# A change to a kernel

A Trainium2 kernel in raw Bass. Each change is traced through the code before it is run; then its result is given, and at the end why.

## The inputs

From the reference program:

~~~python
kernel_name = 'mk_prb_d2_jaxref_r8_40acb0'
~~~

The reference program's inputs, by name, type and shape:

~~~text
L0_attn_x: float32 [4, 512, 128]
L0_attn_W_disp: float32 [128, 256]
L0_attn_W_val: float32 [128, 128]
L0_attn_rel_pos_emb: float32 [64, 16]
L0_attn_W_strain: float32 [16, 16]
L0_attn_W_pos: float32 [16, 16]
L0_attn_W_bond: float32 [16, 1]
L0_attn_W_dmg: float32 [16, 16]
L0_attn_b_dmg: float32 [16]
L0_attn_W_dmg_out: float32 [16, 1]
L0_attn_b_dmg_out: float32 [1]
L0_attn_W_cproj: float32 [128, 128]
L0_ffn_scale: float32 [128]
L0_ffn_gate_w: float32 [16, 128]
L0_ffn_gate_b: float32 [16]
L0_ffn_mlp1_w: float32 [16, 256, 128]
L0_ffn_mlp1_b: float32 [16, 256]
L0_ffn_mlp2_w: float32 [16, 128, 128]
L0_ffn_mlp2_b: float32 [16, 128]
L1_attn_w_qkv: float32 [128, 384]
L1_attn_w_out: float32 [128, 128]
L1_ffn_rw1: float32 [128, 512]
L1_ffn_rb1: float32 [512]
L1_ffn_rw2: float32 [512, 8]
L1_ffn_rb2: float32 [8]
L1_ffn_W1: float32 [8, 128, 512]
L1_ffn_b1: float32 [8, 512]
L1_ffn_W2: float32 [8, 512, 128]
L1_ffn_b2: float32 [8, 128]
~~~

## The kernel

This version passes the check below. Parts that the changes do not touch are left out, as marked.

~~~python
from contextlib import ExitStack
import concourse.bass as bass
# ... lines 3 to 8 stand in the diff
P = 128
B, T, C = 4, 512, 128
NT = T // P
TT = B * NT
H0, BD, HS = 16, 16, 8
WIN = 64
G = 2
HG = H0 // G
PAD = WIN - 1
TP = PAD + T + 1
JQ = WIN // 4
# ... lines 20 to 22 left out
HQ = 4
# ... lines 24 to 29 stand in the diff
PE_ITEMS = (1, 4, 6)
NPE = len(PE_ITEMS)
SCALE1 = float(C) ** -0.5
class Count:
    def __init__(self, sem):
        self.sem, self.n = sem, 0
    def inc(self, instruction, by=1):
        instruction.then_inc(self.sem, by)
        self.n += by
        return self.n
def chain_of(engine, count):
    def link(instruction):
        engine.wait_ge(count.sem, count.inc(instruction))
    return link
def dram_rows(tensor, offset, dims):
    return bass.AP(tensor=tensor.tensor, offset=tensor.offset + offset, ap=dims)
def build(nc, t_in, out):
    ctx = ExitStack()
    with ctx:
        def sb(name, shape, dt=F32, where=ctx):
            return where.enter_context(nc.sbuf_tensor(name, shape, dt))
        def psum(name, shape, where=ctx):
            return where.enter_context(nc.psum_tensor(name, shape, F32))
        def sem(name):
            return ctx.enter_context(nc.semaphore(name))
        ident = sb("ident", [P, P])
        ACC = sb("ACC", [P, TT, C])
# ... lines 57 to 59 left out
        rstd = sb("rstd", [P, TT])
        attT = sb("attT", [P, G, 2, T])
# ... lines 62 to 68 stand in the diff
            second_layer(nc, t_in, out, l1, sb, psum, sem, ident, ACC, nhalf, stats, mv, rstd, carried)
def top_k_route(v, link, scores, route, m8, gt, eq, c0, c1, small, n_exp, k, exp_ready, exp_done):
    n = scores.shape[1]
    for t in range(n):
        last = v.max(m8[:, t, :], scores[:, t, :])
    link(last)
    full = [P, n, n_exp]
# ... lines 76 to 79 left out
    src, dst = eq, c0
    step = 1
# ... lines 82 to 84 left out
        src, dst = dst, (c1 if dst is c0 else c0)
# ... lines 86 to 94 left out
    link(v.tensor_reduce(small[:, 0, :], route[:], AX.X, ALU.add))
    link(v.reciprocal(small[:, 1, :], small[:, 0, :]))
# ... lines 97 to 103 stand in the diff
    w2T = sb("w2T", [P, E0, C], F32, l0)
# ... lines 105 to 113 left out
    DHL = sb("DHL", [P, 2, B, TP], F32R, l0)
    eyes = sb("eyes", [P, 2, P], F32R, l0)
    AD = sb("AD", [P, 2, B, TP], F32, l0)
# ... lines 117 to 124 stand in the diff
        TF = sb("TF", [P, TT, C], F32, su)
        w1r = sb("w1r", [P, E0, C], F32, su)
# ... lines 127 to 149 left out
        gt = sb("gt", [P, TT, E0], F32, su)
# ... lines 151 to 154 left out
        S = [psum(f"su{i}", [P, 512], su) for i in range(8)]
        block = su.enter_context(nc.Block())
# ... lines 157 to 163 stand in the diff
        misc_pe, misc_sb, mlp_pe, mlp_sb = sem("misc_pe"), sem("misc_sb"), sem("mlp_pe"), sem("mlp_sb")
        mzt_pe, mzt_sb, gT_sb, sT_pe = sem("mzt_pe"), sem("mzt_sb"), sem("gT_sb"), sem("sT_pe")
        @block.sync
        def _(sp):
# ... lines 168 to 170 left out
            with nc.allow_non_contiguous_dma(reason="small weights"):
# ... lines 172 to 185 left out
                sp.dma_start(gb[:], dram_rows(t_in["L0_ffn_gate_b"], 0, [[0, P], [1, E0]])).then_inc(d_gate_w, 16)
                sp.dma_start(scl[:], dram_rows(t_in["L0_ffn_scale"], 0, [[1, P], [1, 1]])).then_inc(d_gate_w, 16)
                sp.dma_start(b1r[:], t_in["L0_ffn_mlp1_b"]).then_inc(d_gate_w, 16)
# ... lines 189 to 199 stand in the diff
            link(pool.memset(ident[:], 0.0))
            pool.affine_select(out=ident[:], in_=ident[:], compare_op=ALU.not_equal, fill=1.0, base=0,
                               pattern=[[-1, P]], channel_multiplier=1).then_inc(const_ready, 1)
            pool.memset(nhalf[:], -0.5)
            link(pool.memset(ones8[:], 1.0))
            link(pool.affine_select(out=mask8[:], in_=ones8[:], compare_op=ALU.is_ge, fill=0.0, base=0,
                                    pattern=[[-BD, HG]], channel_multiplier=1))
# ... lines 207 to 220 left out
            for hh in range(4):
                last = pool.memset(lones[:, hh, 8 * hh:8 * hh + 8], 1.0)
            link(last)
# ... lines 224 to 230 stand in the diff
            for b in range(B):
# ... lines 232 to 376 left out
    w1_staged, h_ready, xg_ready, sig_ready, s_ready, y_ready, y_used = (
        sem(n) for n in ("w1_staged", "h_ready", "xg_ready", "sig_ready", "s_ready", "y_ready", "y_used"))
    sd_ready, sd_taken = sem("sd_ready"), sem("sd_taken")
    zm_ready, zt_ready, mx_ready, zs_ready, ex_ready = (sem(n) for n in ("zm_ready", "zt_ready", "mx_ready", "zs_ready", "ex_ready"))
    d_out = [sem("d_skew0"), sem("d_skew1")]
# ... lines 382 to 388 stand in the diff
            xg = sb(f"xg{g}", [P, 2, T], F32, lp)
            t2 = sb(f"t2{g}", [P, 2, T], F32, lp)
            w1s = sb(f"w1s{g}", [P, I0], F32, lp)
            LG = psum(f"LG{g}", [P, 2, 2, T], lp)
            SD = psum(f"SD{g}", [P, 2, T], lp)
            PH = psum(f"PH{g}", [P, T], lp)
            PY = psum(f"PY{g}", [P, 4, C], lp)
# ... lines 396 to 445 left out
                def combine(c, it, u):
                    v.wait_ge(y_ready, u + 1)
                    for i in range(4):
                        a = ACC[:, 4 * c + i, :]
                        ins = v.scalar_tensor_tensor(out=a, in0=PY[:, i, :], scalar=route[:, 4 * c + i, bass.ds(HG * g + it, 1)],
                                                     in1=a, op0=ALU.mult, op1=ALU.add)
                    ins.then_inc(y_used, 1)
# ... lines 453 to 529 left out
            def _(pe):
# ... lines 531 to 591 left out
                strain(1, 0, 0, 32)
# ... lines 593 to 599 stand in the diff
            rc = sb(f"rc{g}", [P, 2, P], F32, sm)
            ZT = psum(f"ZT{g}", [P, JQ, P], sm)
            W = [psum(f"W{g}{i}", [P, 4, P], sm) for i in range(4)]
            block = sm.enter_context(nc.Block())
# ... lines 604 to 625 stand in the diff
                v.tensor_tensor(zh, zh, mz[:], ALU.add).then_inc(zm_ready, 1)
                def weigh(ti):
                    m, par = M0 + ti, ti % 2
                    v.wait_ge(zt_ready, m + 1)
# ... lines 630 to 638 stand in the diff
                        v.wait_ge(band_pe, 8 * (M0 + ti) + i + 1)
                        v.tensor_copy(wtT[:, 4 * i:4 * i + 4, :], W[i % 2][:]).then_inc(band_dve, 1)
                def divide(ti):
# ... lines 642 to 644 left out
                    v.wait_ge(rc_ready, m + 1)
# ... lines 646 to 653 stand in the diff
                divide(1)
# ... lines 655 to 658 left out
            def _(act):
# ... lines 660 to 666 stand in the diff
                        act.copy(AD[:, i // 4, i % 4, PAD:PAD + T], W[i % 2][:].rearrange("p n t -> p (n t)")).then_inc(ad_sb, 1)
                def gather(ti):
                    m = M0 + ti
                    act.wait_ge(vw_pe, m + 1)
                    act.wait_ge(vp_zero, g + 1)
                    act.wait_ge(nd_pe, m)
                    for hh in range(4):
                        ins = act.copy(vp[:, :, hh:HG:4, 8 * hh:8 * hh + 8],
                                       W[2][:].rearrange("p a c -> p (a c)").rearrange("p (n h e) -> p n h e", n=8, e=HS)[:, :, hh:HG:4, :])
                    ins.then_inc(vw_sb, 1)
                    for i in range(0, 8, 2):
                        act.wait_ge(band_pe, 8 * m + i + 1)
                        act.copy(wtT[:, 4 * i:4 * i + 4, :], W[i % 2][:]).then_inc(band_act, 1)
                weigh(0)
# ... lines 681 to 688 stand in the diff
                gather(3)
            @block.tensor
            def _(pe):
                def weigh(ti):
                    m = M0 + ti
                    pe.wait_ge(zs_ready, m)
                    for q in range(JQ):
                        mm = pe.transpose(ZT[:, q, :], Z[:, q, P * ti:P * ti + P], ident[:])
# ... lines 697 to 746 left out
                weigh(3)
# ... lines 748 to 757 stand in the diff
    VA = sb("VA", [P, NT, H1, 32], F32, l1)
    NX = sb("NX", [P, NT, HQ, 4, 32], F32, l1)
    wq = sb("wq", [P, HQ, 4, 4, 8], F32, l1)
    wk = sb("wk", [P, HQ, 4, 4, 8], F32, l1)
# ... lines 762 to 767 stand in the diff
    zcol = sb("zcol", [P, 1], F32, l1)
    sel = sb("sel", [P, P], F32, l1)
    outd = out.rearrange("b t c -> (b t) c").rearrange("(n p) c -> p n c", p=P)
    d_w = [sem(f"l1_w{i}") for i in range(3)]
# ... lines 772 to 787 stand in the diff
        small = sb("small1", [P, 2, TT], F32, su)
        gateT = sb("gateT", [E1, TT, P], F32, su)
# ... lines 790 to 802 stand in the diff
        gt_pe, gt_sb, b2_pe, b2_sb = sem("gt_pe"), sem("gt_sb"), sem("b2_pe1"), sem("b2_sb1")
        @block.sync
        def _(sp):
            with nc.allow_non_contiguous_dma(reason="small weights"):
                sp.dma_start(wqkv[:], t_in["L1_attn_w_qkv"].rearrange("k (s n) -> k s n", s=3)).then_inc(d_w[0], 16)
                sp.dma_start(wv[:], t_in["L1_attn_w_qkv"][:, 2 * C:3 * C]).then_inc(d_w[0], 16)
                sp.dma_start(rw1[:], t_in["L1_ffn_rw1"]).then_inc(d_w[0], 16)
                sp.dma_start(rb1r[:], t_in["L1_ffn_rb1"].rearrange("(a p) -> a p", p=P)).then_inc(d_w[0], 16)
# ... lines 811 to 824 stand in the diff
            link = chain_of(pool, s_pool)
            pool.memset(wo[:], 0.0)
# ... lines 827 to 833 stand in the diff
                link(pool.tensor_scalar(rstd[:, r], mv[:, r, 1], EPS, 1.0, ALU.add, ALU.mult))
# ... lines 835 to 864 left out
        def _(v):
# ... lines 866 to 883 left out
            normalised(B - 1)
# ... lines 885 to 894 stand in the diff
                                 rb2[:].unsqueeze(1).unsqueeze(1).to_broadcast([P, B, NT, E1]), ALU.add))
            top_k_route(v, link, sc, gate, m8, gt, eq, c0, c1, small, E1, K1, exp_ready, exp_done).then_inc(gate_ready, 1)
# ... lines 897 to 922 left out
            def turn(b):
                pe.wait_ge(xn_ready, b + 1)
                for i in range(NT):
                    last = pe.transpose(S[b][:, P * i:P * i + P], XN[:, NT * b + i, :], ident[:])
                last.then_inc(xT_pe, 1)
# ... lines 928 to 980 left out
                last.then_inc(b2_pe, 1)
# ... lines 982 to 996 stand in the diff
    tasks = ["q0", "q1", "k0", "k1", "v"] + [f"s{p}.{t}" for p in range(HP) for t in range(NT)] + ["t0", "t1"]
# ... lines 998 to 1003 left out
    assert USES % 2 == 0
# ... lines 1005 to 1015 stand in the diff
        return USES * b + use[name] + 1
    def may_fill(b, name):
# ... lines 1018 to 1068 stand in the diff
                mm = pe.matmul(bank[:, n, :], w[:, 2 * int(name[1]) + n].rearrange("p h s d -> p (h s d)"), XB[:], start=True, stop=True)
            mm.then_inc(filled, 1)
        def scores(b, p, kind, t):
            q = p // 2
            rows, cols = (QS, KS) if kind == "s" else (KS, QS)
            bank = fill(b, f"{kind}{p}.{t}")
            for n in range(2):
                r = 64 * (p % 2) + 32 * n
                mm = pe.matmul(bank[:, n, :], rows[r:r + 32, q, P * t:P * t + P], cols[r:r + 32, q, :], start=True, stop=True)
            mm.then_inc(filled, 1)
        def values(b, q, t):
            if t == 0:
                for i in range(NT - 2, NT):
                    pe.wait_ge(freed[slot_of(f"e{2 * q + 1}.{i}")], is_emptied(b, f"e{2 * q + 1}.{i}"))
                pe.wait_ge(nd_copied, HQ * b + q + 1)
            for hh in range(4):
                mm = pe.matmul(PN[32 * hh:32 * hh + 32, :], VA[:, t, 4 * q + hh, :], EX[:, q % 2, hh, t, :],
                               start=(t == 0), stop=(t == NT - 1))
            if t == NT - 1:
                mm.then_inc(nd_ready, 1)
        def sums(b, q):
            bank = fill(b, f"d{q}")
# ... lines 1091 to 1116 stand in the diff
                for n in range(2):
# ... lines 1118 to 1145 stand in the diff
                for q in range(HQ):
                    mm = pe.matmul(bank[:, 0, P * i:P * i + P], AT[:, q, P * i:P * i + P], wo[:, q, :],
                                   start=(q == 0), stop=(q == HQ - 1))
# ... lines 1149 to 1161 stand in the diff
            bias = zcol[:, 0:1] if name[0] == "q" else onesrow[:, 0:1]
            act.activation(dst, SS[:, slot_of(name), :, :], ACT.Identity, bias=bias).then_inc(hi_ready, 1)
        def exps(b, p, t):
            name = f"e{p}.{t}"
            hh = 2 * (p % 2)
            act.wait_ge(filled, is_filled(b, name))
            act.activation(EX[:, p // 2 % 2, hh:hh + 2, t, :], SS[:, slot_of(name), :, :], ACT.Exp, scale=SCALE1
                           ).then_inc(freed[slot_of(name)], 1)
        def copy_nd(b, q):
            act.wait_ge(nd_ready, HQ * b + q + 1)
# ... lines 1172 to 1202 stand in the diff
            v.wait_ge(hi_ready, 4 * b + use[name] + 1)
# ... lines 1204 to 1206 left out
        def maxima(b, p, t):
            name = f"s{p}.{t}"
            hh = 2 * (p % 2)
# ... lines 1210 to 1243 stand in the diff
            m = MX[:].rearrange("p t q h -> p (t q) h")
# ... lines 1245 to 1247 left out
            v.scalar_tensor_tensor(out=nx[:, :, :, 25], in0=m, scalar=-1.0, in1=nx[:, :, :, 24], op0=ALU.mult,
                                   op1=ALU.subtract).then_inc(nx_ready, 1)
# ... lines 1250 to 1266 stand in the diff
    import numpy as np
# ... lines 1268 to 1278 left out
~~~

## The check

Each version is built for the chip and then run in the instruction-level simulator with its race detector on. The run must end, and the outputs must be finite and agree with the reference within bounds. A version can fail by a data race, a semaphore race, a deadlock, NaN or inf, wrong values, a read of memory that it has not written, or a refusal by the build. The simulator fills memory that was never written with NaN and refuses most reads of bytes that still belong to an earlier tile.

## Change 1, to the kernel above

~~~diff
--- before.py
+++ after.py
@@ -3,6 +3,8 @@
 from concourse import mybir
 F32 = mybir.dt.float32
 F32R = mybir.dt.float32r
+I32 = mybir.dt.int32
+U32 = mybir.dt.uint32
 ALU = mybir.AluOpType
 ACT = mybir.ActivationFunctionType
 AX = mybir.AxisListType
@@ -24,6 +26,10 @@
 HP = H1 // 2
 E1, K1, FF = 8, 2, 512
 FQ = FF // P
+TILES = B * T * K1 // P + E1 - 1
+GROUPS = -(-TILES // 4)
+ROWS = 4 * GROUPS * P
+AHEAD = 3
 EPS = 1e-5
 MASKED = -3.0e38
 RING = 4
@@ -62,7 +68,8 @@
         wcp = sb("wcp", [P, G, C])
         route = sb("route", [P, TT, E0])
         b2r = sb("b2r", [E0, C])
-        carried = (attT, wcp, route, b2r)
+        d_zero = sem("d_zero")
+        carried = (attT, wcp, route, b2r, d_zero, [])
         with ExitStack() as l0:
             first_layer(nc, t_in, l0, sb, psum, sem, ident, ACC, nhalf, stats, mv, rstd, carried)
         with ExitStack() as l1:
@@ -97,7 +104,7 @@
     return v.tensor_tensor(route[:], route[:], small[:, 1, :].unsqueeze(2).to_broadcast(full), ALU.mult)
 def first_layer(nc, t_in, l0, sb, psum, sem, ident, ACC, nhalf, stats, mv, rstd, carried):
     x = t_in["L0_attn_x"].rearrange("b t c -> (b t) c").rearrange("(n p) c -> p n c", p=P)
-    attT, wcp, route, b2r = carried
+    attT, wcp, route, b2r, d_zero, _ = carried
     xnT = sb("xnT", [P, B, TP], F32, l0)
     tT = sb("tT", [P, B, T], F32, l0)
     w1T = sb("w1T", [P, E0, I0], F32, l0)
@@ -117,8 +124,10 @@
     Z = sb("Z", [P, JQ, T], F32, l0)
     d_x = [sem(f"d_x{b}") for b in range(B)]
     ad_pe, ad_sb, dh_ready, dl_ready = sem("ad_pe"), sem("ad_sb"), sem("dh_ready"), sem("dl_ready")
-    d_attn_w, d_gate_w, d_mlp_w, d_band0 = sem("d_attn_w"), sem("d_gate_w"), sem("d_mlp_w"), sem("d_band0")
-    band = nc.dram_tensor("band", [2, 2, 32, 64, P], F32, kind="Internal").ap()
+    d_attn_w, d_gate_w, d_mlp_w = sem("d_attn_w"), sem("d_gate_w"), sem("d_mlp_w")
+    xs = nc.dram_tensor("xs", [ROWS, C], F32, kind="Internal").ap()
+    carried[-1].append(xs)
+    band = nc.dram_tensor("band", [2, P, 32 * P], F32, kind="Internal").ap()
     with ExitStack() as su:
         X = sb("X", [P, TT, C], F32, su)
         XN = sb("XN", [P, TT, C], F32, su)
@@ -157,7 +166,7 @@
         s_pool, s_dve = Count(sem("su_pool")), Count(sem("su_dve"))
         mv_ready, rstd_ready, ss_ready, r2_ready = (sem(n) for n in ("mv_ready", "rstd_ready", "ss_ready", "r2_ready"))
         const_ready, xn_ready, tf_ready = sem("const_ready"), sem("xn_ready"), sem("tf_ready")
-        blk_ready, zero_ready, mt_ready = sem("blk_ready"), sem("zero_ready"), sem("mt_ready")
+        blk_ready, z_zero, mt_ready = sem("blk_ready"), sem("z_zero"), sem("mt_ready")
         xnT_pe, tT_pe, xnT_sb, tT_sb = sem("xnT_pe"), sem("tT_pe"), sem("xnT_sb"), sem("tT_sb")
         wt_pe, wt_sb, wad_pe, wad_sb = sem("wt_pe"), sem("wt_sb"), sem("wad_pe"), sem("wad_sb")
         gate_pe, exp_ready, exp_done = sem("gate_pe"), sem("exp_ready"), sem("exp_done")
@@ -189,11 +198,12 @@
                 sp.dma_start(w1r[:], dram_rows(t_in["L0_ffn_mlp1_w"], 0, [[2 * C, I0], [2 * I0 * C, E0], [1, C]])).then_inc(d_mlp_w, 16)
                 sp.dma_start(w2r[:], t_in["L0_ffn_mlp2_w"].rearrange("e h i -> h e i")).then_inc(d_mlp_w, 16)
                 sp.dma_start(b2r[:], t_in["L0_ffn_mlp2_b"]).then_inc(d_mlp_w, 16)
-            sp.wait_ge(zero_ready, 1)
-            flat = band.rearrange("a k n r s -> (a k n r s)").rearrange("(p f) -> p f", p=P)
+            sp.wait_ge(z_zero, 1)
+            flat = xs.rearrange("(p n) c -> p (n c)", p=P)
+            span = GROUPS * 4 * C // 4
             for i in range(4):
-                sp.dma_start(flat[:, 2048 * i:2048 * i + 2048], Z[:, 0:4, :].rearrange("p q t -> p (q t)")).then_inc(d_band0, 16)
-            sp.wait_ge(d_band0, 64)
+                sp.dma_start(flat[:, span * i:span * i + span], Z[:, 0:4, :].rearrange("p q t -> p (q t)")[:, 0:span]).then_inc(d_zero, 16)
+            sp.wait_ge(d_zero, 64)
         @block.gpsimd
         def _(pool):
             link = chain_of(pool, s_pool)
@@ -224,7 +234,7 @@
             pool.memset(AD[:, :, :, 0:PAD], 0.0)
             pool.memset(AD[:, :, :, PAD + T:TP], 0.0)
             pool.memset(xnT[:, :, 0:PAD], 0.0)
-            pool.memset(xnT[:, :, PAD + T:TP], 0.0).then_inc(zero_ready, 1)
+            pool.memset(xnT[:, :, PAD + T:TP], 0.0).then_inc(z_zero, 1)
         @block.vector
         def _(v):
             link = chain_of(v, s_dve)
@@ -382,7 +392,7 @@
     d_in = [sem("d_band_in0"), sem("d_band_in1")]
     band_pe, band_act, band_dve, vw_pe, vw_sb, nd_pe, rc_ready, att_ready = (
         sem(n) for n in ("band_pe", "band_act", "band_dve", "vw_pe", "vw_sb", "nd_pe", "rc_ready", "att_ready"))
-    vp_zero = sem("vp_zero")
+    vp_zero, pad_zero = sem("vp_zero"), sem("pad_zero")
     for g in range(G):
         with ExitStack() as lp:
             ring = sb(f"ring{g}", [P, RING, 2, B, T], F32, lp)
@@ -593,7 +603,7 @@
                 runs(pe, body)
         with ExitStack() as sm:
             vp = sb(f"vp{g}", [P, 8, HG, 32], F32, sm)
-            zs = sb(f"zs{g}", [P, 2, 32, JQ, 4], F32, sm)
+            zs = sb(f"zs{g}", [P, 32, 2 * WIN], F32, sm)
             wide = sb(f"wide{g}", [P, 2, 32, P], F32, sm)
             wtT = sb(f"wtT{g}", [P, 32, P], F32, sm)
             mx = sb(f"mx{g}", [P, 2, 32], F32, sm)
@@ -604,22 +614,24 @@
             M0 = NT * g
             @block.gpsimd
             def _(pool):
+                pool.memset(zs[:, :, WIN:], 0.0).then_inc(pad_zero, 1)
                 pool.memset(vp[:], 0.0).then_inc(vp_zero, 1)
             @block.sync
             def _(sp):
                 for ti in range(NT):
                     m, par = M0 + ti, ti % 2
+                    if ti == 0:
+                        sp.wait_ge(pad_zero, g + 1)
                     sp.wait_ge(ex_ready, m + 1)
                     if ti >= 2:
                         sp.wait_ge(d_in[par], 32 * (m // 2))
-                    for k in range(2):
-                        dst = dram_rows(band, (par * 2 + k) * 32 * 64 * P, [[P + 1, 64], [64 * P, 32], [1, WIN]])
-                        sp.dma_start(dst, zs[64 * k:64 * k + 64, par].rearrange("r n q j -> r n (q j)")).then_inc(d_out[par], 16)
-                    sp.wait_ge(d_out[par], 32 * (m // 2 + 1))
+                    sp.dma_start(band[par], zs[:].rearrange("r n s -> r (n s)")).then_inc(d_out[par], 16)
+                    sp.wait_ge(d_out[par], 16 * (m // 2 + 1))
                     if ti >= 2:
                         sp.wait_ge(band_pe, 8 * (m - 1))
                     for k in range(2):
-                        sp.dma_start(wide[64 * k:64 * k + 64, par], band[par, k].rearrange("n r s -> r n s")).then_inc(d_in[par], 16)
+                        rows = dram_rows(band, (par * 2 + k) * 64 * 32 * P, [[32 * P - 1, 64], [1, 32 * P]])
+                        sp.dma_start(wide[64 * k:64 * k + 64, par].rearrange("r n s -> r (n s)"), rows).then_inc(d_in[par], 16)
             @block.vector
             def _(v):
                 zh = Z[:, :, 0:WIN]
@@ -630,9 +642,9 @@
                     zt = ZT[:].rearrange("p q (n j) -> p n q j", j=4)
                     v.tensor_reduce(mx[:, par], zt, AX.XY, ALU.max).then_inc(mx_ready, 1)
                     v.wait_ge(mx_ready, m + 1)
-                    if ti >= 2:
-                        v.wait_ge(d_out[par], 32 * (m // 2))
-                    v.tensor_tensor(zs[:, par], zt, mx[:, par].unsqueeze(2).unsqueeze(3).to_broadcast([P, 32, JQ, 4]),
+                    if ti >= 1:
+                        v.wait_ge(d_out[1 - par], 16 * ((m - 1) // 2 + 1))
+                    v.tensor_tensor(zs[:, :, 0:WIN].rearrange("p n (q j) -> p n q j", j=4), zt, mx[:, par].unsqueeze(2).unsqueeze(3).to_broadcast([P, 32, JQ, 4]),
                                     ALU.subtract).then_inc(zs_ready, 1)
                 def turn(ti):
                     for i in range(1, 8, 2):
@@ -646,8 +658,8 @@
                     v.tensor_tensor(attT[:, g, :, P * ti:P * ti + P], W[3][:, 2:4, :], rc[:], ALU.mult).then_inc(att_ready, 1)
                 weigh(0)
                 weigh(1)
+                turn(0)
                 weigh(2)
-                turn(0)
                 divide(0)
                 turn(1)
                 weigh(3)
@@ -660,7 +672,7 @@
                 def weigh(ti):
                     m, par = M0 + ti, ti % 2
                     act.wait_ge(zs_ready, m + 1)
-                    act.activation(zs[:, par], zs[:, par], ACT.Exp).then_inc(ex_ready, 1)
+                    act.activation(zs[:, :, 0:WIN], zs[:, :, 0:WIN], ACT.Exp).then_inc(ex_ready, 1)
                 def next_ad():
                     for i in range(8):
                         act.wait_ge(ad_pe, 8 + i + 1)
@@ -681,8 +693,8 @@
                 weigh(1)
                 if g < G - 1:
                     next_ad()
+                gather(0)
                 weigh(2)
-                gather(0)
                 gather(1)
                 weigh(3)
                 gather(2)
@@ -748,10 +760,9 @@
                 for ti in range(1, NT):
                     gather(ti)
 def second_layer(nc, t_in, out, l1, sb, psum, sem, ident, ACC, nhalf, stats, mv, rstd, carried):
-    attT, wcp, route, b2r = carried
+    attT, wcp, route, b2r, d_zero, (xs,) = carried
+    ys = nc.dram_tensor("ys", [ROWS, C], F32, kind="Internal").ap()
     xT = sb("xT", [P, B, T], F32, l1)
-    W1 = sb("W1", [P, 2, E1, FF], F32R, l1)
-    W2 = sb("W2", [P, E1, FQ, C], F32, l1)
     b1c = sb("b1c", [P, E1, FQ], F32, l1)
     rb1c = sb("rb1c", [P, FQ], F32, l1)
     rw2 = sb("rw2", [P, FQ, 32], F32, l1)
@@ -762,6 +773,23 @@
     wv = sb("wv", [P, C], F32, l1)
     wo = sb("wo", [P, HQ, C], F32, l1)
     gate = sb("gate", [P, TT, E1], F32, l1)
+    gt = sb("gt1", [P, TT, E1], F32, l1)
+    XN = sb("XN2", [P, TT, C], F32, l1)
+    low = sb("low1", [P, P], F32, l1)
+    ones = sb("ones1", [P, P], F32, l1)
+    steps = sb("steps", [P, ROWS // P], F32, l1)
+    cum = sb("cum1", [P, 2, TT, E1], F32, l1)
+    place = sb("place", [P, TT, E1], F32, l1)
+    pick1 = sb("pick1", [P, 2, TT, E1], F32, l1)
+    above = sb("above", [P, E1, TT], F32, l1)
+    ends = sb("ends", [P, 2, E1], F32, l1)
+    held = sb("held", [P, 2, E1], F32, l1)
+    owner = sb("owner", [P, ROWS // P, E1], F32, l1)
+    ownerf = sb("ownerf", [P, ROWS // P], F32, l1)
+    owneri = sb("owneri", [P, ROWS // P], I32, l1)
+    slotf = sb("slotf", [P, K1, TT], F32, l1)
+    sloti = sb("sloti", [P, K1, TT], U32, l1)
+    gates = sb("gates", [P, K1, TT], F32, l1)
     b2r1 = sb("b2r1", [E1, C], F32, l1)
     neglo = sb("neglo", [P, 2], F32, l1)
     onesrow = sb("onesrow", [P, 1], F32, l1)
@@ -772,16 +800,13 @@
     ms_ready = sem("ms_ready")
     with ExitStack() as su:
         rw1 = sb("rw1", [P, FF], F32, su)
-        W1f = sb("W1f", [P, E1, FF], F32, su)
         wqkv = sb("wqkv", [P, 3, C], F32, su)
-        XN = sb("XN2", [P, TT, C], F32, su)
         b1r = sb("b1r1", [E1 * FQ, P], F32, su)
         rb1r = sb("rb1r", [FQ, P], F32, su)
         rb2 = sb("rb2", [P, E1], F32, su)
         HR = sb("HR", [P, FQ, B, T], F32, su)
         sc = sb("sc", [P, TT, E1], F32, su)
         m8 = sb("m81", [P, TT, 8], F32, su)
-        gt = sb("gt1", [P, TT, E1], F32, su)
         eq = sb("eq1", [P, TT, E1], F32, su)
         c0 = sb("c01", [P, TT, E1], F32, su)
         c1 = sb("c11", [P, TT, E1], F32, su)
@@ -790,13 +815,11 @@
         picked = sb("picked", [P, 2, 4], F32, su)
         routeT = sb("routeT", [E0, TT, P], F32, su)
         scT = sb("scT", [P, T], F32, su)
-        ones = sb("ones1", [P, P], F32, su)
         S = [psum(f"sv{i}", [P, 512], su) for i in range(8)]
         block = su.enter_context(nc.Block())
         s_pool, s_dve = Count(sem("sv_pool")), Count(sem("sv_dve"))
         mv_ready, rstd_ready, xn_ready = sem("mv_ready1"), sem("rstd_ready1"), sem("xn_ready1")
         w_zero, w_ready, xT_pe, xT_sb = sem("w_zero"), sem("w_ready"), sem("xT_pe"), sem("xT_sb")
-        w1_high = sem("w1_high")
         b_pe, b_sb, hr_pe, hr_sb, sc_pe = sem("b_pe"), sem("b_sb"), sem("hr_pe"), sem("hr_sb"), sem("sc_pe")
         exp_ready, exp_done, gate_ready = sem("exp_ready1"), sem("exp_done1"), sem("gate_ready")
         rt_pe, rt_sb, cp_pe, sT_sb, sT_pe = (sem(n) for n in ("rt_pe", "rt_sb", "cp_pe", "sT_sb1", "sT_pe1"))
@@ -811,14 +834,11 @@
                 sp.dma_start(rb2[:], dram_rows(t_in["L1_ffn_rb2"], 0, [[0, P], [1, E1]])).then_inc(d_w[0], 16)
                 sp.dma_start(b1r[:], t_in["L1_ffn_b1"].rearrange("e (a p) -> (e a) p", p=P)).then_inc(d_w[0], 16)
                 sp.dma_start(b2r1[:], t_in["L1_ffn_b2"]).then_inc(d_w[0], 16)
-                sp.dma_start(W1f[:], t_in["L1_ffn_W1"].rearrange("e k f -> k e f")).then_inc(d_w[1], 16)
-                sp.dma_start(W2[:], t_in["L1_ffn_W2"].rearrange("e (a p) c -> p e a c", p=P)).then_inc(d_w[1], 16)
                 sp.wait_ge(w_zero, 1)
                 sp.dma_start(rw2[:, :, 0:E1], t_in["L1_ffn_rw2"].rearrange("(a p) e -> p a e", p=P)).then_inc(d_w[2], 16)
                 wout = t_in["L1_attn_w_out"].rearrange("(q h e) n -> h e q n", q=HQ, e=HD)
                 for hh in range(4):
                     sp.dma_start(wo[32 * hh:32 * hh + HD, :, :], wout[hh]).then_inc(d_w[2], 16)
-            sp.wait_ge(d_w[1], 32)
             sp.wait_ge(d_w[2], 80)
         @block.gpsimd
         def _(pool):
@@ -827,7 +847,9 @@
             pool.memset(rw2[:], 0.0).then_inc(w_zero, 1)
             pool.memset(wq[:], 0.0)
             pool.memset(wk[:], 0.0)
+            pool.iota(steps[:], pattern=[[1, ROWS // P]], base=0, channel_multiplier=0, allow_small_or_imprecise_dtypes=True)
             link(pool.memset(ones[:], 1.0))
+            link(pool.affine_select(out=low[:], in_=ones[:], compare_op=ALU.is_gt, fill=0.0, base=0, pattern=[[1, P]], channel_multiplier=-1))
             for b in range(B):
                 r = slice(NT * b, NT * b + NT)
                 pool.wait_ge(mv_ready, b + 1)
@@ -885,10 +907,6 @@
             v.wait_ge(b_pe, 1)
             v.tensor_copy(b1c[:].rearrange("p e a -> p (e a)"), S[1][:, 0:E1 * FQ])
             v.tensor_copy(rb1c[:], S[1][:, 64:64 + FQ]).then_inc(b_sb, 1)
-            v.wait_ge(d_w[1], 32)
-            v.tensor_copy(W1[:, 0], W1f[:]).then_inc(w1_high, 1)
-            v.wait_ge(w1_high, 1)
-            v.tensor_tensor(W1[:, 1], W1f[:], W1[:, 0].bitcast(F32), ALU.subtract)
             v.wait_ge(sT_pe, 1)
             link(v.tensor_tensor(sc[:].rearrange("p (b i) e -> p b i e", b=B),
                                  S[0][:, :].rearrange("p (i b e) -> p b i e", i=NT, b=B)[:, :, :, 0:E1],
@@ -982,15 +1000,20 @@
     KS = sb("KS", [P, HQ, T], F32R, l1)
     QS = sb("QS", [P, HQ, T], F32R, l1)
     XB = sb("XB", [P, T], F32, l1)
-    XP = sb("XP", [P, 2, T], F32R, l1)
     MX = sb("MX", [P, NT, HQ, 4], F32, l1)
     EX = sb("EX", [P, 2, 4, NT, T], F32, l1)
     hi = EX[:, 1, 0:2, 0:2, :]
     ND = sb("ND", [P, 2, T], F32, l1)
     AT = attT[:].rearrange("p g b t -> p (g b) t")
-    HB = sb("HB", [P, 2, FQ, T], F32, l1)
+    HB = sb("HB", [P, 2, FQ, P], F32, l1)
+    w1s = sb("w1s", [P, AHEAD, FF], F32, l1)
+    w2s = sb("w2s", [P, AHEAD, FQ, C], F32, l1)
+    xl = sb("xl", [P, 2, 4, C], F32, l1)
+    xsT = sb("xsT", [P, 2, 4, P], F32, l1)
+    yo = sb("yo", [P, 2, 4, C], F32, l1)
+    yg = (XN, xT[:].rearrange("p b (n c) -> p (b n) c", c=C))
     SS = psum("SS", [P, 2, 2, T], l1)
-    PHh = psum("PHh", [P, 2, T], l1)
+    PHh = psum("PHh", [P, 2, 4, P], l1)
     PYy = psum("PYy", [P, 4, C], l1)
     PN = psum("PN", [P, T], l1)
     block = l1.enter_context(nc.Block())
@@ -1005,11 +1028,14 @@
     use = {name: n for n, name in enumerate(tasks)}
     filled = sem("slot_filled")
     freed = [sem("slot0_freed"), sem("slot1_freed")]
-    xp_high, xp_ready = sem("xp_high"), sem("xp_ready")
     xb_ready, hi_ready, nx_hi, nx_ready = (sem(n) for n in ("xb_ready", "hi_ready", "nx_hi", "nx_ready"))
     nd_ready, nd_copied, at_ready = (sem(n) for n in ("nd_ready1", "nd_copied", "at_ready"))
-    h_ready, h_relu, y_ready, y_used, d_done = (sem(n) for n in ("h_ready1", "h_relu", "y_ready1", "y_used1", "d_done"))
-    UH, UE = E1 * FQ, E1
+    counts_pe, slots_ready, table_ready = sem("counts_pe"), sem("slots_ready"), sem("table_ready")
+    d_scatter, d_gather, d_done = sem("d_scatter"), [sem(f"d_gather{b}") for b in range(B)], sem("d_done")
+    d_w1, d_w2 = [sem(f"d_w1_{n}") for n in range(AHEAD)], [sem(f"d_w2_{n}") for n in range(AHEAD)]
+    d_xl, d_yo = [sem("d_xl0"), sem("d_xl1")], [sem("d_yo0"), sem("d_yo1")]
+    ph_ready, ph_done, y_pe, y_out, combined = (sem(n) for n in ("ph_ready", "ph_done", "y_pe", "y_out", "combined"))
+    s_disp = Count(sem("s_disp"))
     def slot_of(name):
         return use[name] % 2
     def is_filled(b, name):
@@ -1018,51 +1044,118 @@
         return (USES // 2) * b + use[name] // 2 + 1
     def is_emptied(b, name):
         return may_fill(b, name) + 1
-    blocks = [("h", 0)]
-    for e in range(1, E1):
-        blocks += [("h", e), ("y", e - 1)]
-    blocks += [("y", E1 - 1)]
-    def pieces(first, end):
-        return [(*blocks[n // 4], n % 4) for n in range(first, end)]
-    def after_scores(p, t):
-        return 12 + NT * p + t, 13 + NT * p + t
-    share = [(48, 52), (52, 56), (56, 60), (60, 62)]
+    pieces = []
+    for tile in range(TILES):
+        if tile % 4 == 0:
+            pieces.append(("x", tile // 4))
+        pieces.append(("h", tile))
+        if tile >= 1:
+            pieces.append(("y", tile - 1))
+    pieces.append(("y", TILES - 1))
+    bank_use = {piece: n for n, piece in enumerate(x for x in pieces if x[0] != "y")}
+    tiles_of = [min(4, TILES - 4 * n) for n in range(GROUPS)]
+    taken, parts = 0, {}
+    for b in range(1, B):
+        for phase in ("s", "e"):
+            for n in range(HP * NT):
+                if phase == "s":
+                    one = (n % 4 != 3) if b < B - 1 else (n % 2 == 0)
+                else:
+                    one = b < B - 1 and n % 8 in (1, 4, 6)
+                k = 1 if one and taken < len(pieces) else 0
+                parts[b, phase, n] = pieces[taken:taken + k]
+                taken += k
+    assert taken == len(pieces)
+    def part(b, phase, n):
+        return parts.get((b, phase, n), [])
     @block.sync
     def _(sp):
-        with sp.Fori(0, B) as b:
+        def load(n):
+            if n >= 2:
+                sp.wait_ge(ph_ready, bank_use["x", n - 2] + 1)
+            sp.dma_start(xl[:, n % 2, :, :], xs[4 * P * n:4 * P * n + 4 * P, :].rearrange("(n p) c -> p n c", p=P)).then_inc(d_xl[n % 2], 16)
+        def store(n):
+            sp.wait_ge(y_out, n + 1)
+            sp.dma_start(ys[4 * P * n:4 * P * n + 4 * P, :].rearrange("(n p) c -> p n c", p=P), yo[:, n % 2, :, :]).then_inc(d_yo[n % 2], 16)
+        def weights(n):
+            s = n % AHEAD
+            e = sp.value_load(owneri[0:1, n:n + 1], min_val=0, max_val=E1 - 1)
+            if n >= AHEAD:
+                sp.wait_ge(ph_ready, bank_use["h", n - AHEAD] + 1)
+            sp.dma_start(w1s[:, s, :], t_in["L1_ffn_W1"][bass.ds(e, 1), :, :].rearrange("o k f -> k (o f)")).then_inc(d_w1[s], 16)
+            if n >= AHEAD:
+                sp.wait_ge(y_pe, n - AHEAD + 1)
+            sp.dma_start(w2s[:, s, :, :], t_in["L1_ffn_W2"][bass.ds(e, 1), :, :].rearrange("o (a p) c -> p (o a) c", p=P)).then_inc(d_w2[s], 16)
+        sp.wait_ge(table_ready, 1)
+        for n in range(AHEAD):
+            weights(n)
+        sp.wait_ge(d_scatter, 16 * TT * K1)
+        load(0)
+        load(1)
+        for kind, n in pieces:
+            if kind == "x" and n + 2 < GROUPS:
+                load(n + 2)
+            if kind == "y":
+                if n + AHEAD < TILES:
+                    weights(n + AHEAD)
+                if n == TILES - 1 or n % 4 == 3:
+                    store(n // 4)
+        for b in range(B):
             sp.wait_ge(freed[slot_of("o")], is_emptied(b, "o"))
-            sp.dma_start(outd[:, bass.ds(NT * b, NT), :], ACC[:, bass.ds(NT * b, NT), :]).then_inc(d_done, 16)
+            sp.wait_ge(combined, b + 1)
+            sp.dma_start(outd[:, NT * b:NT * b + NT, :], ACC[:, NT * b:NT * b + NT, :]).then_inc(d_done, 16)
         sp.wait_ge(d_done, 16 * B)
     @block.gpsimd
     def _(pool):
         pool.sem_inc(freed[0], 1)
         pool.sem_inc(freed[1], 1)
-        pool.sem_inc(h_relu, 2)
-        pool.sem_inc(y_ready, 2)
-        pool.sem_inc(y_used, 1)
         pool.sem_inc(nd_copied, 1)
         pool.sem_inc(at_ready, 2)
+        pool.wait_ge(slots_ready, 1)
+        for t in range(TT):
+            for k in range(K1):
+                pool.indirect_dma_start(xs[:, :], bass.IndirectOffsetOnAxis(ap=sloti[:, k, t:t + 1], axis=0), XN[:, t, :], None,
+                                        bounds_check=ROWS - 1, oob_is_err=True).then_inc(d_scatter, 16)
+        for n in range(2):
+            pool.wait_ge(d_yo[n], 16 * ((GROUPS + 1 - n) // 2))
+        pool.wait_ge(xb_ready, B)
+        for t in range(TT):
+            for k in range(K1):
+                pool.indirect_dma_start(yg[k][:, t, :], None, ys[:, :], bass.IndirectOffsetOnAxis(ap=sloti[:, k, t:t + 1], axis=0),
+                                        bounds_check=ROWS - 1, oob_is_err=True).then_inc(d_gather[t // NT], 16)
     @block.tensor
     def _(pe):
         def fill(b, name):
             pe.wait_ge(freed[slot_of(name)], may_fill(b, name))
             return SS[:, slot_of(name), :, :]
-        def experts(b, first, end):
-            for kind, e, n in pieces(first, end):
-                if kind == "h":
-                    pe.wait_ge(h_relu, UH * b + FQ * e + n + 1)
-                    for k, (wp, xp) in enumerate(((0, 0), (0, 1), (1, 0))):
-                        mm = pe.matmul(PHh[:, n % 2, :], W1[:, wp, e, P * n:P * n + P], XP[:, xp, :], start=(k == 0), stop=(k == 2))
-                    mm.then_inc(h_ready, 1)
+        def experts(todo):
+            for kind, n in todo:
+                if kind == "y":
+                    g = n // 4
+                    pe.wait_ge(ph_done, bank_use["h", n] + 1)
+                    pe.wait_ge(d_w2[n % AHEAD], 16 * (n // AHEAD + 1))
+                    if n % 4 == 0 and g:
+                        pe.wait_ge(y_out, g)
+                    for a in range(FQ):
+                        mm = pe.matmul(PYy[:, n % 4, :], HB[:, n % 2, a, :], w2s[:, n % AHEAD, a, :],
+                                       start=(a == 0), stop=(a == FQ - 1))
+                    mm.then_inc(y_pe, 1)
                     continue
-                if n == 0:
-                    pe.wait_ge(h_relu, UH * b + FQ * e + FQ + 2)
-                    pe.wait_ge(y_used, UE * b + e + 1)
+                s = bank_use[kind, n]
+                if s >= 2:
+                    pe.wait_ge(ph_done, s - 1)
+                if kind == "x":
+                    pe.wait_ge(d_xl[n % 2], 16 * (n // 2 + 1))
+                    for i in range(4):
+                        mm = pe.transpose(PHh[:, s % 2, i, :], xl[:, n % 2, i, :], ident[:])
+                    mm.then_inc(ph_ready, 1)
+                    continue
+                pe.wait_ge(ph_done, bank_use["x", n // 4] + 1)
+                pe.wait_ge(d_w1[n % AHEAD], 16 * (n // AHEAD + 1))
                 for a in range(FQ):
-                    mm = pe.matmul(PYy[:, n, :], HB[:, e % 2, a, P * n:P * n + P], W2[:, e, a, :],
-                                   start=(a == 0), stop=(a == FQ - 1))
-                if n == NT - 1:
-                    mm.then_inc(y_ready, 1)
+                    mm = pe.matmul(PHh[:, s % 2, a, :], w1s[:, n % AHEAD, P * a:P * a + P],
+                                   xsT[:, n // 4 % 2, n % 4, :], start=True, stop=True)
+                mm.then_inc(ph_ready, 1)
         def project(b, w, name):
             bank = fill(b, name)
             for n in range(2):
@@ -1091,26 +1184,25 @@
             pe.wait_ge(nd_copied, HQ * b + q + 2)
             pe.matmul(bank[:, 0, :], sel[:], ND[:, q % 2, :], start=True, stop=True).then_inc(filled, 1)
         pe.wait_ge(ms_ready, 2)
-        with pe.Fori(0, B) as b:
+        counted = gt[:].rearrange("p t e -> p (t e)")
+        pe.matmul(PHh[:, 0, 0, :], low[:], counted, start=True, stop=True)
+        pe.matmul(PHh[:, 1, 0, :], ones[:], counted, start=True, stop=True).then_inc(counts_pe, 1)
+        for b in range(B):
             pe.wait_ge(xb_ready, b + 1)
             project(b, wq, "q0")
             project(b, wq, "q1")
-            pe.wait_ge(xp_ready, b + 1)
-            experts(b, 0, 4)
             project(b, wk, "k0")
             project(b, wk, "k1")
             bank = fill(b, "v")
             for i in range(NT):
                 mm = pe.matmul(bank[:, 0, P * i:P * i + P], XB[:, P * i:P * i + P], wv[:], start=True, stop=True)
             mm.then_inc(filled, 1)
-            experts(b, 4, 12)
             for k in ("k0", "k1"):
                 pe.wait_ge(freed[slot_of(k)], is_emptied(b, k))
             for p in range(HP):
                 for t in range(NT):
                     scores(b, p, "s", t)
-                    experts(b, *after_scores(p, t))
-            experts(b, 44, 46)
+                    experts(part(b, "s", NT * p + t))
             pe.wait_ge(nx_ready, b + 1)
             for i in range(2):
                 bank = fill(b, f"t{i}")
@@ -1118,28 +1210,20 @@
                     for t in range(NT):
                         mm = pe.transpose(bank[:, n, P * t:P * t + P], NX[:, t, 2 * i + n].rearrange("p h r -> p (h r)"), ident[:])
                 mm.then_inc(filled, 1)
-            experts(b, 46, 48)
             for i in range(2):
                 pe.wait_ge(freed[slot_of(f"t{i}")], is_emptied(b, f"t{i}"))
             for q in range(HQ):
-                for hh in range(4):
-                    p, t = 2 * q + hh // 2, 2 * (hh % 2)
+                for n in range(2 * NT):
+                    p, t = 2 * q + n // NT, n % NT
                     scores(b, p, "e", t)
-                    if q == 0:
-                        experts(b, share[0][0] + hh, share[0][0] + hh + 1)
-                    else:
-                        values(b, q - 1, hh)
-                    scores(b, p, "e", t + 1)
+                    if q >= 1 and n % 2 == 0:
+                        values(b, q - 1, n // 2)
+                    experts(part(b, "e", 2 * NT * q + n))
                 if q >= 1:
-                    first, end = share[q]
-                    experts(b, first, (first + end) // 2)
                     sums(b, q - 1)
-                    experts(b, (first + end) // 2, end)
             for t in range(NT):
                 values(b, HQ - 1, t)
-            experts(b, 62, 63)
             sums(b, HQ - 1)
-            experts(b, 63, 64)
             pe.wait_ge(at_ready, HQ * b + HQ + 2)
             bank = fill(b, "o")
             for i in range(NT):
@@ -1149,13 +1233,25 @@
             mm.then_inc(filled, 1)
     @block.scalar
     def _(act):
-        def experts(b, first, end):
-            for kind, e, n in pieces(first, end):
-                if kind == "h":
-                    if n == 0:
-                        act.wait_ge(y_ready, UE * b + e + 1)
-                    act.wait_ge(h_ready, UH * b + FQ * e + n + 1)
-                    act.activation(HB[:, e % 2, n, :], PHh[:, n % 2, :], ACT.Relu, bias=b1c[:, e, n:n + 1]).then_inc(h_relu, 1)
+        def experts(todo):
+            for kind, n in todo:
+                if kind == "y":
+                    continue
+                s = bank_use[kind, n]
+                if kind == "x":
+                    act.wait_ge(ph_ready, s + 1)
+                    act.copy(xsT[:, n % 2], PHh[:, s % 2]).then_inc(ph_done, 1)
+                    continue
+                if n == 0:
+                    act.wait_ge(table_ready, 1)
+                e = act.value_load(owneri[0:1, n:n + 1], min_val=0, max_val=E1 - 1)
+                act.wait_ge(ph_ready, s + 1)
+                if n >= 2:
+                    act.wait_ge(y_pe, n - 1)
+                for a in range(FQ):
+                    ins = act.activation(HB[:, n % 2, a, :], PHh[:, s % 2, a, :], ACT.Relu,
+                                         bias=b1c[:, bass.ds(e, 1), a:a + 1].rearrange("p o a -> p (o a)"))
+                ins.then_inc(ph_done, 1)
         def high_part(b, name):
             act.wait_ge(filled, is_filled(b, name))
             dst = hi[:, slot_of(name)].bitcast(F32R)
@@ -1172,31 +1268,73 @@
             act.wait_ge(at_ready, HQ * b + q + 1)
             act.copy(ND[:, q % 2, :], PN[:]).then_inc(nd_copied, 1)
         act.wait_ge(ms_ready, 2)
-        with act.Fori(0, B) as b:
+        for b in range(B):
             high_part(b, "q0")
             high_part(b, "q1")
-            experts(b, 0, 4)
             high_part(b, "k0")
             high_part(b, "k1")
             act.wait_ge(filled, is_filled(b, "v"))
             act.copy(VA[:, :, :, 0:HD], SS[:, slot_of("v"), 0, :].rearrange("p (t h e) -> p t h e", t=NT, e=HD)
                      ).then_inc(freed[slot_of("v")], 1)
-            experts(b, 4, 48)
+            for n in range(HP * NT):
+                experts(part(b, "s", n))
             for q in range(HQ):
                 if q >= 2:
                     act.wait_ge(nd_ready, HQ * b + q - 1)
-                for hh in range(4):
-                    p, t = 2 * q + hh // 2, 2 * (hh % 2)
-                    exps(b, p, t)
-                    exps(b, p, t + 1)
-                    if q == 0:
-                        experts(b, share[0][0] + hh, share[0][0] + hh + 1)
+                for n in range(2 * NT):
+                    exps(b, 2 * q + n // NT, n % NT)
+                    experts(part(b, "e", 2 * NT * q + n))
                 if q >= 1:
                     copy_nd(b, q - 1)
-                    experts(b, *share[q])
             copy_nd(b, HQ - 1)
     @block.vector
     def _(v):
+        link = chain_of(v, s_disp)
+        def dispatch():
+            tot = PHh[:, 1, 0, :].rearrange("p (t e) -> p t e", t=TT)
+            before = PHh[:, 0, 0, :].rearrange("p (t e) -> p t e", t=TT)
+            full = [P, TT, E1]
+            v.wait_ge(counts_pe, 1)
+            link(v.tensor_copy(pick1[:, 0], tot))
+            src, step = pick1[:, 0], 1
+            for n in range(4):
+                dst = cum[:, n % 2]
+                v.tensor_copy(dst[:, 0:step, :], src[:, 0:step, :])
+                link(v.tensor_tensor(dst[:, step:, :], src[:, step:, :], src[:, :TT - step, :], ALU.add))
+                src, step = dst, 2 * step
+            total = cum[:, 1, TT - 1, :]
+            v.tensor_tensor(cum[:, 0], cum[:, 1], tot, ALU.subtract)
+            link(v.scalar_tensor_tensor(out=above[:], in0=steps[:, 0:TT].unsqueeze(1).to_broadcast([P, E1, TT]), scalar=float(P),
+                                        in1=total.unsqueeze(2).to_broadcast([P, E1, TT]), op0=ALU.mult, op1=ALU.is_lt))
+            v.tensor_tensor(place[:], cum[:, 0], before, ALU.add)
+            link(v.tensor_reduce(held[:, 0, :], above[:], AX.X, ALU.add))
+            src, step = held[:, 0], 1
+            for n in range(3):
+                dst = ends[:, n % 2]
+                v.tensor_copy(dst[:, 0:step], src[:, 0:step])
+                link(v.tensor_tensor(dst[:, step:], src[:, step:], src[:, :E1 - step], ALU.add))
+                src, step = dst, 2 * step
+            last = ends[:, 0, :]
+            tiles = ROWS // P
+            v.tensor_tensor(owner[:], last.unsqueeze(1).to_broadcast([P, tiles, E1]), steps[:].unsqueeze(2).to_broadcast([P, tiles, E1]), ALU.is_le)
+            link(v.tensor_tensor(held[:, 1, :], last, held[:, 0, :], ALU.subtract))
+            v.tensor_reduce(ownerf[:], owner[:], AX.X, ALU.add)
+            link(v.scalar_tensor_tensor(out=place[:], in0=held[:, 1, :].unsqueeze(1).to_broadcast(full), scalar=float(P), in1=place[:],
+                                        op0=ALU.mult, op1=ALU.add))
+            v.tensor_scalar(owneri[:], ownerf[:], float(E1 - 1), None, ALU.min).then_inc(table_ready, 1)
+            src, step = gt, 1
+            for n in range(3):
+                dst = pick1[:, n % 2]
+                v.tensor_copy(dst[:, :, 0:step], src[:, :, 0:step])
+                link(v.tensor_tensor(dst[:, :, step:], src[:, :, step:], src[:, :, :E1 - step], ALU.add))
+                src, step = dst, 2 * step
+            for k in range(K1):
+                link(v.scalar_tensor_tensor(out=pick1[:, 1], in0=pick1[:, 0], scalar=float(k + 1), in1=gt[:], op0=ALU.is_equal, op1=ALU.mult))
+                v.tensor_tensor(cum[:, 0], pick1[:, 1], place[:], ALU.mult)
+                link(v.tensor_tensor(cum[:, 1], pick1[:, 1], gate[:], ALU.mult))
+                v.tensor_reduce(slotf[:, k, :], cum[:, 0], AX.X, ALU.add)
+                link(v.tensor_reduce(gates[:, k, :], cum[:, 1], AX.X, ALU.add))
+            v.tensor_copy(sloti[:], slotf[:]).then_inc(slots_ready, 1)
         def low_part(b, name, dst):
             s = slot_of(name)
             i = int(name[1])
@@ -1210,34 +1348,39 @@
             v.wait_ge(filled, is_filled(b, name))
             v.tensor_reduce(MX[:, t, p // 2, hh:hh + 2], SS[:, slot_of(name), :, :], AX.X, ALU.max
                             ).then_inc(freed[slot_of(name)], 1)
-        def experts(b, first, end):
-            for kind, e, n in pieces(first, end):
-                if kind == "y" and n == NT - 1:
-                    v.wait_ge(y_ready, UE * b + e + 3)
-                    for i in range(NT):
-                        a = ACC[:, bass.ds(NT * b + i, 1), :].rearrange("p o c -> p (o c)")
-                        ins = v.scalar_tensor_tensor(out=a, in0=PYy[:, i, :], scalar=gate[:, bass.ds(NT * b + i, 1), e],
-                                                     in1=a, op0=ALU.mult, op1=ALU.add)
-                    ins.then_inc(y_used, 1)
+        def experts(todo):
+            for kind, n in todo:
+                g, w = n // 4, tiles_of[n // 4] if kind == "y" else 0
+                if kind == "y" and n % 4 == w - 1:
+                    v.wait_ge(y_pe, n + 1)
+                    if g >= 2:
+                        v.wait_ge(d_yo[g % 2], 16 * (g // 2))
+                    v.tensor_copy(yo[:, g % 2, 0:w, :], PYy[:, 0:w, :]).then_inc(y_out, 1)
         def normalise(b, q):
             slot = slot_of(f"d{q}")
             v.wait_ge(filled, is_filled(b, f"d{q}"))
             v.reciprocal(AT[:, q, :], SS[:, slot, 0, :]).then_inc(freed[slot], 1)
             v.wait_ge(freed[slot], is_emptied(b, f"d{q}"))
             v.tensor_tensor(AT[:, q, :], ND[:, q % 2, :], AT[:, q, :], ALU.mult).then_inc(at_ready, 1)
-        with v.Fori(0, B) as b:
-            xb = xT[:, bass.ds(b, 1), :].rearrange("p o t -> p (o t)")
-            v.tensor_copy(XB[:], xb).then_inc(xb_ready, 1)
-            v.tensor_copy(XP[:, 0, :], xb).then_inc(xp_high, 1)
-            v.wait_ge(xp_high, b + 1)
-            v.tensor_tensor(XP[:, 1, :], xb, XP[:, 0, :].bitcast(F32), ALU.subtract).then_inc(xp_ready, 1)
+        def combine(b):
+            v.wait_ge(d_gather[b], 16 * NT * K1)
+            if b < B - 1:
+                v.wait_ge(freed[slot_of("o")], is_emptied(b, "o"))
+            for k in range(K1):
+                if k:
+                    link(ins)
+                for t in range(NT * b, NT * b + NT):
+                    a = ACC[:, t, :]
+                    ins = v.scalar_tensor_tensor(out=a, in0=yg[k][:, t, :], scalar=gates[:, k, t:t + 1], in1=a, op0=ALU.mult, op1=ALU.add)
+            ins.then_inc(combined, 1)
+        for b in range(B):
+            v.tensor_copy(XB[:], xT[:, b, :]).then_inc(xb_ready, 1)
             for name, dst in (("q0", QS), ("q1", QS), ("k0", KS), ("k1", KS)):
                 low_part(b, name, dst)
-            experts(b, 4, 12)
             for p in range(HP):
                 for t in range(NT):
                     maxima(b, p, t)
-                    experts(b, *after_scores(p, t))
+                    experts(part(b, "s", NT * p + t))
             for t in range(NT - 2, NT):
                 name = f"s{HP - 1}.{t}"
                 v.wait_ge(freed[slot_of(name)], is_emptied(b, name))
@@ -1250,17 +1393,25 @@
             for i in range(2):
                 name = f"t{i}"
                 v.wait_ge(filled, is_filled(b, name))
-                part = QS[:, 2 * i:2 * i + 2, :]
-                v.tensor_tensor(part, part.bitcast(F32), SS[:, slot_of(name), :, :], ALU.add).then_inc(freed[slot_of(name)], 1)
-            experts(b, 44, 52)
-            for q in range(1, HQ):
-                normalise(b, q - 1)
-                experts(b, *share[q])
+                part_q = QS[:, 2 * i:2 * i + 2, :]
+                v.tensor_tensor(part_q, part_q.bitcast(F32), SS[:, slot_of(name), :, :], ALU.add).then_inc(freed[slot_of(name)], 1)
+            if b == 0:
+                dispatch()
+            for q in range(HQ):
+                for n in range(2 * NT):
+                    experts(part(b, "e", 2 * NT * q + n))
+                if q >= 1:
+                    normalise(b, q - 1)
+                    if b == B - 1 and q >= 2:
+                        combine(q - 2)
             normalise(b, HQ - 1)
-            experts(b, 62, 64)
+            if b == B - 1:
+                combine(2)
+                combine(3)
             v.wait_ge(filled, is_filled(b, "o"))
-            v.wait_ge(y_used, UE * b + UE + 1)
-            a = ACC[:, bass.ds(NT * b, NT), :].rearrange("p t c -> p (t c)")
+            if b == B - 1:
+                v.wait_ge(combined, B)
+            a = ACC[:, NT * b:NT * b + NT, :].rearrange("p t c -> p (t c)")
             v.tensor_tensor(a, a, SS[:, slot_of("o"), 0, :], ALU.add).then_inc(freed[slot_of("o")], 1)
 _OUT = ((B, T, C), "float32")
 def kernel(**inputs):
~~~

### Trace

1. Diff in order.
- New I32/U32. Constants: TILES = 4·512·2/128+7 = 39, GROUPS = 10, ROWS = 5120, AHEAD = 3.
- `carried` gains `d_zero` and a list that passes DRAM `xs`. `band` becomes [2,128,4096].
- `zero_ready` is renamed `z_zero`. Z now zeroes `xs` instead of `band`.
- Skew: `zs` becomes one [P,32,128] buffer with a zero pad and `pad_zero`. One plain store, two skewed loads, new `d_out` counts, and `turn(0)`/`gather(0)` move before `weigh(2)`.
- Second layer: W1, W2, W1f and XP leave. gt, XN and ones move to `l1`. Dispatch tables, w1s/w2s/xl/xsT/yo and `ys` arrive. PHh becomes [P,2,4,P].
- Loops are unrolled; sync streams expert weights, gpsimd scatters and gathers rows, and vector gains `dispatch` and `combine`.

2. Zeroing `xs`. Each partition has 40·128 = 5120 elements; span = 1280, times 4 = 5120, and the source slice of 1280 fits Z's 2048. `z_zero` rides on the last gpsimd memset, where `zero_ready` was. Sync then waits `d_zero` 64 before Z is reused. All of `xs` is written.

3. Does the skewed load return the right bytes? Row r reads flat index 4095r + 128n + s, which is row r, column 128n + s − r. For s < r it lands at position 128+s−r ≥ 65 of block n−1, in the zero pad. For n = 0 it lands in row r−1's last block, also pad. For k=0, r=0 it starts exactly at the base; for k=1, r=1 it reaches row 64's pad. All 4096 columns are stored, and sync waits `pad_zero` g+1 first. This closes on values.

4. Single `zs` buffer. Vector at m waits `d_out[1 - par]` ≥ 16·((m−1)//2+1). At m=1: d_out[0] ≥ 16, store 0. At m=2: d_out[1] ≥ 16, store 1. At m=7: d_out[0] ≥ 64, store 6. Each is exactly the prior store. Scalar's Exp follows `zs_ready`, and the store follows `ex_ready`. Ordered.

5. Does the reordering deadlock? Vector is weigh0, weigh1, turn0, weigh2, divide0, turn1, weigh3. turn0 needs tensor's band work for tile 0, fed by load 0, which has no wait on a later tile. Scalar runs gather0 at the same point, so the W banks drain from both sides. Sync's store 2 precedes its `band_pe` ≥ 8 wait, so weigh3 can pass. Tensor's loop `for ti in range(1, NT)` after weigh3 puts gather0 earlier. No cycle among the printed lines; the tensor gather body is left out.

6. Space. EX is 64 KiB; KS, QS, xT, XN, VA, NX, ACC and attT are 8 KiB each; the new streaming buffers w1s, w2s, HB, xl, xsT and yo add 24 KiB. The total is about 185 KiB, under 208. PSUM: SS 4 banks + PHh 2 + PYy 1 + PN 1 = 8. It fits.

7. Dispatch inputs. `low[p,j]` is 1 for j > p, so the first matmul counts earlier partitions and the second counts the tile. The two go to different banks, and `counts_pe` is on the second; the Trainium skill's TensorE page states that matmuls complete in program order. Both `gt` and `ones` are now in `l1`, and the setup block ends before they are read. The lines in `top_k_route` that leave the selection in `gt` are left out.

8. Dispatch arithmetic. Four doublings over 16 end in cum[1]. `above` counts steps·128 < total, i.e. ceil(total/128). Three doublings over 8 end in ends[0]. `owner` counts ends ≤ tile, capped at 7. `place` adds held1·128, the expert's first tile times 128. Worst tile total is 32+7 = 39. Rows are unique. Each unlinked write that vector itself reads back is followed by a linked instruction on the same vector queue before its reader; the Trainium skill's VectorE page warns that back-to-back reads need the semaphore, and `link` supplies it. No instruction takes two PSUM inputs.

9. Does the schedule use every piece? There are 10 x + 39 h + 39 y = 88. Slots: s gives 24+24+16 = 64, e gives 12+12 = 24, in all 88. The assertion holds.

10. PHh reuse. For s ≥ 2 tensor waits `ph_done` ≥ s−1, the evacuation of s−2. For s=0 there is no such wait, though vector read PHh in dispatch: x 0 waits `d_xl[0]`, whose load follows `d_scatter`, which follows `slots_ready`. Closed transitively.

11. HB, w1s, w2s. Scalar at h n waits `y_pe` ≥ n−1, the reader of n−2. Sync reloads after `ph_ready` of h n−3 and `y_pe` n−2. At n=3, `d_w1[0]` must be 32; at n=38, slot 2, 16·13 = 208. One DMA at a time per semaphore. xsT's overwrite follows the transposes of x n, issued after all h of group n−2.

12. PYy and yo. Tensor waits `y_out` g at each group's first tile. Vector's copy of group 9 waits `d_yo[1]` ≥ 64: stores 1, 3, 5, 7. Its w is 3, and slot 3 of yo keeps written data from group 7, so the store reads no NaN. Sequential accumulation groups in one bank never overlap open.

13. Queue cycles. Tensor, scalar and vector take pieces at the same (phase, n) after their score work, and sync follows `pieces`. Store g−2 precedes vector's need at group g. The e loop keeps the old score/value order: n = 2hh gives the same p and t.

14. Gather and combine. gpsimd waits both `d_yo` at 80 (five stores each), then `xb_ready` 4, so XN and xT are dead when overwritten. `d_gather[b]` is waited at its full 128. combine(0..2) wait for the o-add through `freed`; the b = 3 o-add waits `combined` 4; k = 0 and 1 are linked. Sync outputs after `combined` b+1, and combine(3) precedes the last o-add, whose completion sync also waits for.

15. Concurrent scatters. 32 scatters to `xs` are in flight together. Step 8 makes their rows distinct, so the bytes do not overlap, and `d_scatter` 512 is a total. How the detector models an indirect destination does not show, nor does the register cost of 39 `value_load` calls per engine.

16. Forecast: no printed line fails. The riskiest new access is the gather into XN and xT under their old names, closed by `pool.wait_ge(xb_ready, B)` and the `d_yo` waits behind `d_scatter`. What risk remains is in the indirect scatters and the left-out selection in `gt`. A pass is expected.

Verdict before the run: it passes the check (chance of passing: 69 in 100).

### Result

The version passed the check. It also gave the right result on a Trainium2 chip.

## Why change 1 passed

A near version failed with a data race:

~~~text
RaceCondition: Single-core race (core 0)
READ(ACC) without proper synchronization with prior op WRITE(ACC) which is DVE instruction #1189, but this READ is only synchronized with DVE instructions through #1187.
Prior Instruction I-12405 : DVE TensorScalarPtr wait:S[d_gather0]>=128 out=[dt.float32@ACC_set:[[2048, 128], [1, 128]]] in=[dt.float32@XN2_set:[[2048, 128], [1, 128]], dt.float32@gates_set:[[32, 128], [1, 1]], dt.float32@ACC_set:[[2048, 128], [1, 128]]] op0=AluOpType.mult reverse0=False op1=AluOpType.add reverse1=False apply_transpose=False is_tensor_scalar_addr=False is_scalar_tensor_tensor=True is_tensor_tensor_scan=False negate_second_output=False 
[cut]
~~~

From that version to this one:

~~~diff
--- before.py
+++ after.py
@@ -1365,5 +1365,9 @@
         def combine(b):
             v.wait_ge(d_gather[b], 16 * NT * K1)
+            if b < B - 1:
+                v.wait_ge(freed[slot_of("o")], is_emptied(b, "o"))
             for k in range(K1):
+                if k:
+                    link(ins)
                 for t in range(NT * b, NT * b + NT):
                     a = ACC[:, t, :]
@@ -1406,4 +1410,6 @@
                 combine(3)
             v.wait_ge(filled, is_filled(b, "o"))
+            if b == B - 1:
+                v.wait_ge(combined, B)
             a = ACC[:, NT * b:NT * b + NT, :].rearrange("p t c -> p (t c)")
             v.tensor_tensor(a, a, SS[:, slot_of("o"), 0, :], ALU.add).then_inc(freed[slot_of("o")], 1)
~~~

The near version broke at `ACC` in `combine`, where vector instructions follow each other on the same rows. The k = 1 pass reads as `in1=a` what the k = 0 pass wrote; the last o-add reads what `combine(3)` wrote; `combine(0)` to `combine(2)` read what earlier o-adds wrote.

Three lines order these. `link(ins)` increments `s_disp` on the last k = 0 instruction and waits for it. `v.wait_ge(freed[slot_of("o")], is_emptied(b, "o"))` covers the o-add of batches 0 to 2. `v.wait_ge(combined, B)` covers the o-add of batch 3.

The near version lacked all three. Its message names a vector write of `ACC` from `XN2`, which is `yg[0]`, so the k = 0 pass, under `S[d_gather0]>=128`, so batch 0. A later read was synchronized only through #1187, not #1189. The reading instruction is cut; likely it is the k = 1 pass on the same rows, which `link(ins)` now orders.

The rule is the message's, and the Trainium skill's VectorE page agrees: the per-instruction drain does not make a same-engine read-after-write safe without a semaphore. That page also measures that one intervening vector instruction removes the stale read. Three stand between the two passes on a row, so harm on a chip from that pair is unclear; the near version on a chip was not run.

The trace in hindsight. The forecast was right. Step 14 decided it: "k = 0 and 1 are linked", with the waits on `freed` and `combined`; those are the lines the near version lacked.

Step 6's 24 KiB is false: `w1s` and `w2s` take 6 KiB each and `HB`, `xl`, `xsT` and `yo` 4 KiB each, 28 KiB in all, which still fits. Step 13's words on the score/value order of the e loop hold: `values(b, q - 1, n // 2)` still stands between the scores of an even n and of n + 1, and only the `experts` calls moved.

Step 5 rested on a left-out tensor body, step 7 on the left-out selection lines. The pass settles for the simulator step 15's doubt about indirect destinations, and it settles the doubt about `value_load` and step 6's rough space sum; the chip result was also right.

To carry over. When a change adds read-modify-write passes over an accumulator on the vector engine, check that each later pass is ordered behind the last instruction of the earlier one by a wait, directly or through another engine, or an explicit drain, including adds elsewhere in the loop.
